# A change to a kernel

A Trainium2 kernel in raw Bass. Each change is traced through the code before it is run; then its result is given, and at the end why.

## The inputs

From the reference program:

~~~python
kernel_name = 'mk_seq_postln_d1_jaxref_r8_0a2040'
~~~

The reference program's inputs, by name, type and shape:

~~~text
L0_attn_x: float32 [8, 512, 128]
L0_attn_wq: float32 [128, 128]
L0_attn_w_down: float32 [128, 64]
L0_attn_wk_up: float32 [64, 128]
L0_attn_wv_up: float32 [64, 128]
L0_attn_wo: float32 [128, 128]
L0_ffn_norm_weight: float32 [128]
L0_ffn_router_w: float32 [8, 128]
L0_ffn_sw1: float32 [128, 512]
L0_ffn_sb1: float32 [512]
L0_ffn_sw2: float32 [512, 128]
L0_ffn_sb2: float32 [128]
L0_ffn_ew1: float32 [8, 128, 512]
L0_ffn_eb1: float32 [8, 512]
L0_ffn_ew2: float32 [8, 512, 128]
L0_ffn_eb2: float32 [8, 128]
~~~

## The kernel

This version passes the check below. Parts that the changes do not touch are left out, as marked.

~~~python
from contextlib import ExitStack
import numpy as np
import concourse.bass as bass
from concourse import mybir
F32 = mybir.dt.float32
BF16 = mybir.dt.bfloat16
F32R = mybir.dt.float32r
U32 = mybir.dt.uint32
ACT = mybir.ActivationFunctionType
ALU = mybir.AluOpType
AXIS_X = mybir.AxisListType.X
P = 128
N_HEAD = 16
PAGE = 32
ROPE_THETA = 10000.0
TOPK = 2
LN_EPS = 1e-5
RMS_EPS = 1e-8
TOPK_EPS = 1e-6
HALF = 64
PARTS = 3
TERMS = [(0, 1), (1, 0), (0, 0), (2, 0), (0, 2), (1, 1)]
COPIES = [[slice(0, 5, 2), slice(1, 6, 4), slice(3, 4)], [slice(1, 4), slice(0, 6, 5), slice(4, 5)]]
MASK_BIG = -1.0e38
class Engine:
    def __init__(self, engine):
        self.engine, self.past = engine, {}
    def wait_ge(self, sem, value):
        if value > self.past.get(sem.name, 0):
            self.past[sem.name] = value
            self.engine.wait_ge(sem, value)
def due(starts, step, offset=0):
    of = lambda b: offset if isinstance(offset, int) else offset[max(0, b + 3 - len(starts))]
    return [b for b, first in starts.items() if first + of(b) == step]
def build(nc, x, xT_in, wq2, w_downT, wkv_up, wo, norm_weight, router_wT, sw1, sw2, sb2, b1T_in,
          ew1, ew2, eb2, rope_cos, rope_sin, stack_rows, identb_in, ident_in,
          before_in, prior_in, region_in, thresholds_in, upto_in, tile_index_in, token_in, out):
    B, T, E = x.shape
    L = w_downT.shape[0]
    D = E // N_HEAD
    NE, _, H = ew1.shape
    assert E == P and D == 8 and T == 512
    QT = T // P
    NT = B * QT
    HT = H // P
    NP = N_HEAD // 2
    GH = 4
    NG = N_HEAD // GH
    PPB = P // PAGE
    N_MASK = QT * (PPB - 1)
    ROWS_CONST = PARTS + N_MASK
    ROW_TERM = PARTS
    ROW_MASK = ROW_TERM + D * len(TERMS)
    DEPTH = ROW_MASK + N_MASK
    assert DEPTH <= HALF
    SCALE = 1.0 / float(np.sqrt(D))
    VW = 32
    PAIR = 2 * D
    SLOTS = 10
    LAG = 34
    NSTACK = 3
    FT = 2 * P
    ROWS = NT * P + FT
    N_TILES = NT * P * TOPK // FT + NE - 1
    MAX_E_TILES = NT * P // FT
    NPROB = 12
    N_SHARED = NT // 2
    FINAL = [(b, b + 2) for b in range(0, B - 2, 2)] + [(B - 2, B - 1), (B - 1, B)]
    ROW_W = E + 4
    GROUPS = B * NG
    PER_B = NG * SLOTS
    PER_H = PER_B // 2
    STEPS = GROUPS * SLOTS + LAG + 10
    PROJECT = [{b: PER_B * b - (63 if b else 51) for b in range(B)}, {b: PER_B * b - (63 if b else 90) for b in range(B)}]
    FOLD = PROJECT[1][0] + 6
    FIRST = FOLD
    LOADS = [{b: PER_B * b - (23 if b else 32) for b in range(B)}, {b: PER_B * b - (23 if b else 51) for b in range(B)}]
    TOKENS = {b: PER_B * b + 64 for b in range(B)}
    WEIGHTS = {f: PER_B * 7 + (4 if f < 3 else 24 if f in (3, NE) else 44) for f in range(NE + 1)}
    MAXIMA = {(b, half): PER_B * b + PER_H * (half + 1) for b in range(B) for half in range(2)}
    VALUES = {b: PER_B * b + 12 for b in range(B)}
    FINISH = {b: PER_B * (b + 2) for b in range(B)}
    SPLIT = {f: STEPS + 7 * f + (2 if f else -6) for f in range(NE + 1)}
    SHARED = {m: STEPS + 7 * m for m in range(N_SHARED)}
    PLAIN, COS, SWAPPED, SIN = (0, 12), (2, 14), (2, 15), (4, 17)
    ROPE, HIGH, REST1, MID, LOW, STORE = (5, 19), (8, 23), (10, 25), (11, 26), (12, 27), (18, 38)
    HEADS, SHARES_OF = ((4, 4, 0), (6, 6, 1)), (8, 8, 2)
    ATTN_T, ATTN_T_OUT, WO, ADD = (14, 14, 5), (16, 16, 6), (24, 24, 12), (26, 26, 13)
    STATS, AGGR, NORM, XN = ((27, 27, 14), (28, 28, 14)), (30, 30, 15), (46, 46, 16), (55, 55, 17)
    XN_T, XN_T_OUT, XN_LO = (66, 60, 40), (68, 61, 41), (84, 66, 43)
    ROUTER, GATE, TOKEN = (76, 66, 47), (77, 67, 48), (73, 62, 45)
    SIGMOID, ABOVE, EQUAL = ((83, 68, 49), (84, 68, 49)), (85, 69, 50), (86, 69, 50)
    TIES, SUM, ORDER, CHOOSE = (87, 70, 51), (89, 70, 51), (90, 71, 52), (91, 71, 52)
    PICK, SHARES, RANK = ((92, 72, 53), (93, 72, 53)), ((94, 73, 54), (95, 73, 54)), (96, 74, 55)
    AHEAD, ROWS_OF, ROW, META = (98, 75, 56), ((102, 76, 57), (103, 76, 57)), (104, 77, 58), (105, 77, 58)
    SCATTER = [(106 + 2 * n, 80 + 4 * n, 59 + 2 * n) for n in range(TOPK * QT)]
    PLAN = FINISH[B - 1] + META[2] + 1
    LAST = SHARED[N_SHARED - 1] + 10
# ... lines 99 to 139 left out
    with ctx:
        def sb(name, shape, dt=F32, side="left"):
            return ctx.enter_context(nc.sbuf_tensor(name, shape, dt, side=side))
        def sem(name):
            return ctx.enter_context(nc.semaphore(name))
        psum = ctx.enter_context(nc.psum_tensor("psum", [P, 8, 512], F32))
        EXP_BANKS, MAX_BANKS, PV_BANK, MISC_BANKS = (0, 1, 2), (3, 4), 5, (6, 7)
        x_tok = sb("x_tok", [P, NT, E])
        ident = sb("ident", [P, P])
        ident_bf = sb("ident_bf", [P, P], BF16)
        wq_sb = sb("wq_sb", [P, 2, E])
        wkv_sb = sb("wkv_sb", [P, 3, E])
        wo_sb = sb("wo_sb", [P, E])
        nw_col = sb("nw_col", [P, 1])
        rwT_raw, rwT = sb("rwT_raw", [P, NE]), sb("rwT", [P, NE])
        b1T = sb("b1T", [P, (NE + 1) * HT])
        b2_rows = sb("b2_rows", [P, NE + 1, E])
        token = sb("token", [P, NT])
        pad = sb("pad", [P, FT // P, ROW_W])
        spill = sb("spill", [P, 3, FT // P])
        prior, ones = sb("prior", [P, P], BF16), sb("ones", [P, P], BF16)
        region = sb("region", [P, NE])
        filled = sb("filled", [P, NE])
        thresholds = sb("thresholds", [P, NE, MAX_E_TILES])
# ... lines 164 to 166 left out
        minus_half = sb("minus_half", [P, 2 * QT])
        before = sb("before", [P, NE, NE], BF16)
        W = H + HT * E
        Q_WORDS = K_WORDS = NP * T // 2
        S_WORDS = Q_WORDS + K_WORDS
        recycled = sb("recycled", [P, max(2 * S_WORDS, (NE + 1) * W)])
        w_sb = recycled[:, 0:(NE + 1) * W].rearrange("p (f w) -> p f w", w=W)
        FIRST_FFNS = S_WORDS // W
# ... lines 175 to 184 left out
        xn = [sb(f"xn{i}", [P, QT, ROW_W]) for i in range(3)]
# ... lines 186 to 197 left out
        def asb(name, shape, dt=F32):
            return att.enter_context(nc.sbuf_tensor(name, shape, dt))
# ... lines 200 to 206 left out
        V_BLOCK = GH * VW + PAIR
# ... lines 208 to 242 left out
        f_stats = sb("f_stats", [P, 2, QT, 6])
        f_moments = sb("f_moments", [P, NT, 2])
        f_rstd = sb("f_rstd", [P, NT])
        f_shift = sb("f_shift", [P, NT])
        y_pair = recycled[:, 0:B * TOPK * QT * E].rearrange("p (b k q e) -> p b k q e", b=B, k=TOPK, q=QT)
        scr_qk = nc.dram_tensor("scr_qk", [B, 2, 2, len(TERMS), HALF, T], BF16, kind="Internal").ap()
        xs_dram = nc.dram_tensor("xs_dram", [NE * ROWS + FT, ROW_W], F32, kind="Internal").ap()
        ys_dram = nc.dram_tensor("ys_dram", [TOPK * NT * P + 3 * FT, E], F32, kind="Internal").ap()
        scr_m = nc.dram_tensor("scr_m", [B, 2, PARTS * N_HEAD // 2, T], BF16, kind="Internal").ap()
# ... lines 252 to 274 left out
        s_regend, s_pad, s_padtile, s_token = sem("region_end"), sem("pad"), sem("pad_tile"), sem("token")
        s_spill = sem("spill")
        s_xs = [sem(f"xs_in{i}") for i in range(3)]
        s_ys = [sem(f"ys_out{i}") for i in range(3)]
        s_turn, s_xhi, s_xlo, s_w1, s_w2 = (sem(n) for n in ("x_turned", "x_hi", "x_lo", "w1", "w2"))
        s_hid, s_g, s_o, s_y = sem("hid"), sem("g"), sem("o"), sem("y")
        s_meta, s_ready = sem("y_meta"), sem("y_ready")
        s_bias, s_ysum, s_comb = sem("bias"), sem("y_sum"), sem("combined")
        s_yin = [sem(f"y_in{b}") for b in range(B)]
        s_fvar, s_frstd, s_final, s_out = sem("f_var"), sem("f_rstd"), sem("final"), sem("out")
        pe, act, dve, pool, sp = (Engine(e) for e in (nc.tensor, nc.scalar, nc.vector, nc.gpsimd, nc.sync))
        N_LATE = 16 * 14
        N_ROWS = 16 * 6
        N_STORE = 16 * 2 * PARTS
        def pool_did(*key):
            return s_pool, pooled[key] + 1
        def first_did(job, s):
            return s_first, 4 * (1 - s) + ("rope", "rest1", "mid", "low").index(job) + 1
        def spare_bank(key):
            return psum[:, MISC_BANKS[spare[key] % 2], :]
        def full(key):
            return s_full[spare[key] % 2], spare[key] // 2 + 1
        def freed(key):
            return s_free[spare[key] % 2], spare[key] // 2 + 1
        def bank_before(key):
            return s_free[spare[key] % 2], spare[key] // 2
        def load_of(b, half):
            return 16 * (6, 4)[half] * (b // NSTACK + 1)
        def maxima_of(b, half):
            return 32 * (2 * (b // NSTACK) + half + 1)
        def probs_at(G, s):
            return (G * SLOTS + s) % NPROB
        PV_PIECES = [(0, 0, 2 * P), (0, 2 * P, T), (1, P, 5 * P // 2), (1, 5 * P // 2, T), (3, 3 * P, T), (2, 2 * P, T)]
        def pv_of_slot(G, s):
            return 6 * G + (2 if s < GH else 5 if s < 2 * GH else 6)
        def exp_plan(g, s):
            if s < GH:
                return [(g * GH + (s ^ 1), 0, 0)]
            if s < 2 * GH:
                return [(g * GH + (s - GH ^ 1), 1, 0), (g * GH + (s - GH ^ 1), 3, 3 * P)]
            return [(g * GH + (2 * GH + 1 - s) + 2 * i, 2, 2 * P * i) for i in range(2)]
        def max_plan(g, s):
            if s < GH:
                return [(g * GH + s, 3, 0)]
            if s < 2 * GH:
                return [(g * GH + s - GH, 2, 0), (g * GH + s - GH, 0, 3 * P)]
            return [(g * GH + (s - 2 * GH) + 2 * i, 1, 2 * P * i) for i in range(2)]
        def scores_at(step):
            return (*divmod(step - LAG, SLOTS), *divmod(step, SLOTS))
        pair_of = lambda m: slice(2 * m, 2 * m + 2)
        rows_of = lambda dram, first: dram[bass.ds(first, FT), :].rearrange("(j p) e -> p j e", p=P)
        def after_attention(engine):
            engine.wait_ge(*full(("rank", B - 1)))
            engine.wait_ge(*freed(("router", B - 1)))
            engine.wait_ge(s_rows, B)
            engine.wait_ge(*pool_did("xn_lo", B - 1))
            engine.wait_ge(s_outT, GROUPS // 2)
        def sync_program():
            dma = nc.sync.dma_start
            def load_xT(b):
                dma(xT[b % NSTACK][:, :], xT_in[b]).then_inc(s_xT[b % NSTACK], 16)
            def place_rows(i):
                bf = lambda s, first, n: (stack_rows[s, first:first + n, :].bitcast(BF16).unsqueeze(1)
                                          .broadcast_to([n, NP, T]))
                for hp in range(2):
                    r = HALF * hp
                    dma(k_stack[i][r:r + PARTS, :, :], bf(1, 0, PARTS)).then_inc(s_rows_in[i], 16)
                    dma(k_stack[i][r + ROW_MASK:r + DEPTH, :, :], bf(1, PARTS, N_MASK)).then_inc(s_rows_in[i], 16)
                    dma(q_stack[i][r + ROW_MASK:r + DEPTH, :, :], bf(0, PARTS, N_MASK)).then_inc(s_rows_in[i], 16)
            def load_first_rows(b):
                i = b % NSTACK
                if b >= NSTACK:
                    sp.wait_ge(s_exp_full, PER_B * (b - NSTACK + 1))
                for hp in range(2):
                    dma(q_stack[i][HALF * hp:HALF * hp + PARTS, :, :],
                        stack_rows[0, 0:PARTS, :].bitcast(BF16).unsqueeze(1).broadcast_to([PARTS, NP, T])
                        ).then_inc(s_stack[0][i], 16)
            def load_stack(b, s, half):
                i = b % NSTACK
                heads = slice(half * NP // 2, (half + 1) * NP // 2)
                sp.wait_ge(s_store[s], N_STORE * (b + 1))
                for hp in range(2):
                    r = HALF * hp + ROW_TERM
                    dma((q_stack, k_stack)[s][i][r:r + D * len(TERMS), heads, :],
                        scr_qk[b, s, hp].rearrange("n (d j) t -> (n d) j t", d=D)[:, heads, :]
                        ).then_inc(s_stack[half][i], 16)
            def load_weights(f):
                w1, w2 = (sw1, sw2) if f == 0 else (ew1[f - 1], ew2[f - 1])
                dma(w_sb[:, f, 0:H], w1).then_inc(s_weights, 16)
                dma(w_sb[:, f, H:W].rearrange("p (t o) -> p t o", o=E),
                    w2.rearrange("(t p) o -> p t o", p=P)).then_inc(s_weights, 16)
# ... lines 366 to 374 left out
            for step in range(FIRST, LAST):
                for b, half in due(MAXIMA, step, 3):
                    sp.wait_ge(*freed(("maxima", b, half)))
                    dma(scr_m[b, half], mT[half][:, :]).then_inc(s_mst[half], 16)
                    sp.wait_ge(s_mst[half], 16 * (b + 1))
                    sp.wait_ge(s_max, PER_B * b + PER_H * (half + 1))
                    for hp in range(2):
                        dma(q_stack[b % NSTACK][HALF * hp:HALF * hp + PARTS, 4 * half:4 * half + 4, :],
                            scr_m[b, half].rearrange("(c j h) t -> h c j t", c=PARTS, h=2)[hp]
                            ).then_inc(s_mld[b % NSTACK], 16)
                for s in range(2):
                    for b in due(PROJECT[s], step, STORE[s]):
                        for c, job in enumerate(("high", "mid", "low")):
                            if c == 0:
                                sp.wait_ge(s_high[s], b + 1)
                            else:
                                sp.wait_ge(*pool_did(job, b, s) if b else first_did(job, s))
                            for hp in range(2):
                                rows = slice(HALF * hp, HALF * (hp + 1))
# ... lines 394 to 403 left out
                for b in due(VALUES, step, 2):
                    if b + NSTACK < B:
                        sp.wait_ge(*full(("values", b)))
                        load_xT(b + NSTACK)
                if step == LOADS[0][0] + 1:
                    place_rows(1)
                    load_xT(2)
                if step == PER_H + 5:
                    dma(ident[:, :], ident_in).then_inc(s_late, 16)
                    for dst, src in ((wo_sb[:, :], wo), (nw_col[:, :], norm_weight.rearrange("(p a) -> p a", a=1)),
                                     (rwT_raw[:, :], router_wT), (b1T[:, :], b1T_in),
                                     (b2_rows[:, 0, :],
                                      sb2.rearrange("(a n) -> a n", a=1).broadcast_to([P, E])),
                                     (b2_rows[:, 1:, :], eb2.unsqueeze(0).broadcast_to([P, NE, E])),
                                     (token[:, :], token_in), (before[:, :, :], before_in.bitcast(BF16)),
                                     (prior[:, :], prior_in.bitcast(BF16)), (region[:, :], region_in),
                                     (thresholds[:, :, :], thresholds_in), (upto[:, :, :], upto_in),
                                     (tile_index[:, :, :], tile_index_in)):
                        dma(dst, src).then_inc(s_late, 16)
                if step == PER_B + 5:
                    place_rows(2)
# ... lines 425 to 427 left out
                for f, first in WEIGHTS.items():
                    if step == first:
                        sp.wait_ge(s_exp_full, PER_B * (B - 1 if FIRST_FFNS <= f < 2 * FIRST_FFNS else B - 2))
                        load_weights(f)
            sp.wait_ge(s_padtile, 1)
            dma(rows_of(xs_dram, NE * ROWS), pad[:, :, :]).then_inc(s_pad, 16)
            sp.wait_ge(s_regend, 1)
            for e_ in range(NE):
                first = nc.sync.value_load(region_end[0:1, e_:e_ + 1], min_val=0, max_val=NE * ROWS - FT)
                dma(rows_of(xs_dram, first), pad[:, :, :]).then_inc(s_pad, 16)
            after_attention(sp)
            for u in range(N_TILES):
                sp.wait_ge(s_table, 1)
                row = nc.sync.value_load(table[0:1, 1, u:u + 1], min_val=0, max_val=NE * ROWS)
                sp.wait_ge(s_pad, 16 * (NE + 1))
                for i in range(3):
                    sp.wait_ge(s_scatter[i], 16 * TOPK * QT * len(range(i, B, 3)))
                sp.wait_ge(s_turn, u - 2)
                sp.wait_ge(s_meta, 5 * (u - 2))
                dma(x_in[u % 3][:, :, :], rows_of(xs_dram, row)).then_inc(s_xs[u % 3], 16)
            for r in range(3):
                sp.wait_ge(s_ys[r], 16 * 2 * len(range(r, N_TILES, 3)))
            sp.wait_ge(s_o, N_SHARED + N_TILES)
            sp.wait_ge(s_w2, N_TILES)
            sp.wait_ge(s_wlo, NE + 1)
            for b in range(B):
                for k in range(TOPK):
                    first = k * NT * P + b * T
                    dma(y_pair[:, b, k, :, :],
                        ys_dram[first:first + T, :].rearrange("(q p) e -> p q e", p=P)).then_inc(s_yin[b], 16)
            out_v = out.rearrange("b (q p) e -> b p q e", p=P)
            for b in range(B):
                sp.wait_ge(s_final, QT * (b + 1))
                dma(out_v[b], x_tok[:, b * QT:(b + 1) * QT, :]).then_inc(s_out, 16)
            sp.wait_ge(s_out, 16 * B)
        def tensor_program():
            mm, turn = nc.tensor.matmul, nc.tensor.transpose
            def exp_scores(G, s, i):
                b, g = divmod(G, NG)
# ... lines 467 to 514 left out
            def hidden(n, w, xh, xl):
                for i in range(2):
                    bank = psum[:, (2 * n + i) % 4, :]
                    pe.wait_ge(s_g, 2 * (n - 2) + i + 1)
                    for c in range(2):
                        at = slice((2 * i + c) * P, (2 * i + c + 1) * P)
                        dst = bank[:, c * FT:(c + 1) * FT]
                        mm(dst, w[:, 0, at], xh, start=True, stop=False)
                        mm(dst, w[:, 0, at], xl, start=False, stop=False)
                        ins = mm(dst, w[:, 1, at], xh, start=False, stop=True)
                    ins.then_inc(s_hid, 1)
            def project_out(n, w2):
                bank = psum[:, 4 + n % 2, :]
                pe.wait_ge(s_g, 2 * n + 2)
                pe.wait_ge(s_y, n - 1)
                for j in range(2):
                    for t4 in range(HT):
                        ins = mm(bank[:, j * P:(j + 1) * P], g_f[n % 2][:, t4, j * P:(j + 1) * P], w2[:, t4, :],
                                 start=(t4 == 0), stop=(t4 == HT - 1))
                ins.then_inc(s_o, 1)
# ... lines 535 to 646 left out
            for i in range(-1, N_TILES + 1):
                if i + 1 < N_TILES:
                    u = i + 1
                    bank = psum[:, 6 + u % 2, :]
                    pe.wait_ge(s_xs[u % 3], 16 * (u // 3 + 1))
                    pe.wait_ge(s_xlo, u - 1)
                    turn(bank[:, 0:P], x_in[u % 3][:, 0, 0:E], ident[:, :])
                    turn(bank[:, P:2 * P], x_in[u % 3][:, 1, 0:E], ident[:, :]).then_inc(s_turn, 1)
                if 0 <= i < N_TILES:
                    pe.wait_ge(s_xlo, i + 1)
                    pe.wait_ge(s_w1, i + 1)
                    hidden(N_SHARED + i, w1_cur[i % 2], x_hi[i % 2][:, :], x_lo[i % 2][:, :])
                if 0 <= i - 1:
                    pe.wait_ge(s_w2, i)
                    project_out(N_SHARED + i - 1, w2_cur[(i - 1) % 2])
        def scalar_program():
            activate = nc.scalar.activation
            def relu(n, bias):
                for t4 in range(HT):
                    k, c = divmod(t4, 2)
                    act.wait_ge(s_hid, 2 * n + k + 1)
                    act.wait_ge(s_o, n - 1)
                    ins = activate(g_f[n % 2][:, t4, :], psum[:, (2 * n + k) % 4, c * FT:(c + 1) * FT],
                                   ACT.Relu, bias=bias(t4))
                    if c == 1:
                        ins.then_inc(s_g, 1)
            for step in range(FIRST, LAST):
                X, sx, M, s = scores_at(step)
# ... lines 675 to 681 left out
                if sx == 4 and 1 <= X <= GROUPS and X % 2 == 0:
                    b, a = divmod(X // 2 - 1, 2)
                    act.wait_ge(s_pv, 6 * X)
                    if b >= 1:
                        act.wait_ge(*full(("heads", b - 1, 1)))
                    activate(outT[:, a, :], psum[:, PV_BANK, :], ACT.Copy).then_inc(s_outT, 1)
                for b, half in due(MAXIMA, step, 3):
                    act.wait_ge(*full(("maxima", b, half)))
# ... lines 690 to 693 left out
                for b in due(VALUES, step, 2):
# ... lines 695 to 697 left out
                    activate(v_of[b % 2][:, :, :, :, 0:D],
                             spare_bank(("values", b)).rearrange("p (q b i d) -> p q b i d", q=2 * QT, b=2, d=D),
                             ACT.Copy).then_inc(freed(("values", b))[0], 1)
                if step == FOLD + 1:
                    act.wait_ge(*full(("fold", 0)))
                    activate(wkv_sb[:, :, :].rearrange("p k e -> p (k e)"), spare_bank(("fold", 0))[:, 0:3 * E], ACT.Copy
                             ).then_inc(freed(("fold", 0))[0], 1)
                for s_ in range(2):
                    for b in due(PROJECT[s_], step, SIN[s_]):
                        if b == 0:
                            continue
                        act.wait_ge(*full(("swapped", b, s_)))
                        act.wait_ge(*pool_did("rest1", b - 1, s_) if b != 1 else first_did("rest1", s_))
                        activate(turned[s_][:, :], spare_bank(("swapped", b, s_)), ACT.Copy
                                 ).then_inc(freed(("swapped", b, s_))[0], 1)
                    for b in due(PROJECT[s_], step, HIGH[s_]):
                        act.wait_ge(*pool_did("rope", b, s_) if b else first_did("rope", s_))
                        act.wait_ge(s_store[s_], N_STORE * b)
                        activate(parts[s_][:, 0, :], turned[s_][:, :], ACT.Copy).then_inc(s_high[s_], 1)
                for b in due(FINISH, step, ATTN_T_OUT):
                    act.wait_ge(*full(("attnT", b)))
                    if b >= 1:
                        act.wait_ge(*full(("wo", b - 1)))
                    activate(attnT[:, :], spare_bank(("attnT", b)), ACT.Copy).then_inc(freed(("attnT", b))[0], 1)
                for b in due(FINISH, step, XN_T_OUT):
                    act.wait_ge(*full(("xnT", b)))
                    if b >= 1:
                        act.wait_ge(*pool_did("xn_lo", b - 1))
                    activate(xnT[:, :], spare_bank(("xnT", b)), ACT.Copy)
                    activate(xnT_hi[:, b * QT:(b + 1) * QT, :].rearrange("p q t -> p (q t)"),
                             spare_bank(("xnT", b)), ACT.Copy).then_inc(freed(("xnT", b))[0], 1)
                for b in due(FINISH, step, TOKEN):
                    act.wait_ge(s_late, N_LATE)
                    act.wait_ge(s_scatter[b % 3], 16 * TOPK * QT * (b // 3))
                    activate(xn[b % 3][:, :, E + 1], token[:, b * QT:(b + 1) * QT], ACT.Copy).then_inc(s_token, 1)
                for b in due(FINISH, step, GATE):
                    act.wait_ge(*full(("router", b)))
                    if b:
                        act.wait_ge(s_route, 19 * (b - 1) + 10)
                    activate(gate[:, :, :].rearrange("p q n -> p (q n)"),
                             spare_bank(("router", b))[:, 0:QT * NE], ACT.Exp, scale=-1.0
                             ).then_inc(freed(("router", b))[0], 1)
                for f in due(SPLIT, step):
# ... lines 741 to 745 left out
                    for s_ in range(2):
                        act.wait_ge(s_store[s_], N_STORE * B)
                    activate(w1_split[:, f, 0, :], w_sb[:, f, 0:H], ACT.Copy, scale=nw_col[:, 0:1]).then_inc(s_whi, 1)
                for m in due(SHARED, step, 1):
                    relu(m, lambda t4: b1T[:, t4:t4 + 1])
            after_attention(act)
            act.wait_ge(s_table, 1)
            for i in range(-1, N_TILES):
                if i + 1 < N_TILES:
                    u = i + 1
                    act.wait_ge(s_turn, u + 1)
                    act.wait_ge(s_hid, 2 * (N_SHARED + u - 1))
                    activate(x_hi[u % 2][:, :], psum[:, 6 + u % 2, 0:FT], ACT.Copy).then_inc(s_xhi, 1)
                if 0 <= i:
                    expert = nc.scalar.value_load(table[0:1, 0, i:i + 1], min_val=0, max_val=NE - 1)
                    relu(N_SHARED + i, lambda t4: b1T[:, bass.ds((expert + 1) * HT + t4, 1)])
            for b in range(B):
                act.wait_ge(s_frstd, 2 * [first <= b < last for first, last in FINAL].index(True) + 2)
                for t in range(b * QT, (b + 1) * QT):
                    activate(x_tok[:, t, :], x_tok[:, t, :], ACT.Identity, bias=f_shift[:, t:t + 1],
                             scale=f_rstd[:, t:t + 1]).then_inc(s_final, 1)
        def vector_program():
            v = nc.vector
            def plan_tiles():
                dve.wait_ge(*pool_did("xn_lo", B - 1))
                dve.wait_ge(s_outT, GROUPS // 2)
                dve.wait_ge(*freed(("rank", B - 1)))
                v.tensor_copy(region_end[:, :], filled[:, :]).then_inc(s_regend, 1)
                v.tensor_tensor(cum[:, :], filled[:, :], region[:, :], ALU.subtract).then_inc(s_plan, 1)
                dve.wait_ge(s_plan, 1)
                v.tensor_tensor(over[:, :, :], cum[:, :].unsqueeze(2).broadcast_to([P, NE, MAX_E_TILES]),
                                thresholds[:, :, :], ALU.is_gt).then_inc(s_plan, 1)
                dve.wait_ge(s_plan, 2)
                v.tensor_reduce(n_tiles[:, :], over[:, :, :], AXIS_X, ALU.add).then_inc(s_plan, 1)
                dve.wait_ge(s_plan, 3)
                v.tensor_tensor(cum_all[:, :, :], n_tiles[:, :].unsqueeze(1).broadcast_to([P, NE, NE]),
                                upto[:, :, :], ALU.mult).then_inc(s_plan, 1)
                dve.wait_ge(s_plan, 4)
                v.tensor_reduce(cum[:, :], cum_all[:, :, :], AXIS_X, ALU.add).then_inc(s_plan, 1)
                per_tile = lambda a: a[:, :].unsqueeze(1).broadcast_to([P, N_TILES, NE])
                dve.wait_ge(s_plan, 5)
                v.tensor_tensor(passed[:, :, :], tile_index[:, :, :], per_tile(cum), ALU.is_ge).then_inc(s_plan, 1)
                dve.wait_ge(s_plan, 6)
                v.tensor_tensor(passed_n[:, :, :], passed[:, :, :], per_tile(n_tiles), ALU.mult).then_inc(s_plan, 1)
                dve.wait_ge(s_plan, 7)
                v.tensor_reduce(t_before[:, :], passed_n[:, :, :], AXIS_X, ALU.add).then_inc(s_plan, 1)
                v.tensor_reduce(t_expert[:, :], passed[:, :, :], AXIS_X, ALU.add).then_inc(s_plan, 1)
                dve.wait_ge(s_plan, 9)
                v.tensor_tensor(t_before[:, :], tile_index[:, :, 0], t_before[:, :], ALU.subtract).then_inc(s_plan, 1)
                v.tensor_scalar(t_row[:, :], t_expert[:, :], float(ROWS), None, ALU.mult).then_inc(s_plan, 1)
                dve.wait_ge(s_plan, 11)
                v.scalar_tensor_tensor(out=t_row[:, :], in0=t_before[:, :], scalar=float(FT), in1=t_row[:, :],
                                       op0=ALU.mult, op1=ALU.add).then_inc(s_plan, 1)
                v.tensor_scalar(table[:, 0, :], t_expert[:, :], float(NE - 1), None, ALU.min).then_inc(s_plan, 1)
                dve.wait_ge(s_plan, 12)
                v.tensor_scalar(table[:, 1, :], t_row[:, :], float(NE * ROWS), None, ALU.min).then_inc(s_table, 1)
            for step in range(FIRST, LAST):
                if step == FINISH[0] - 4:
# ... lines 804 to 1003 left out
            for i in range(-1, N_TILES + 2):
# ... lines 1005 to 1018 left out
                if i + 1 < N_TILES:
                    u = i + 1
                    dve.wait_ge(s_xhi, u + 1)
                    dve.wait_ge(s_hid, 2 * (N_SHARED + u - 1))
                    v.tensor_tensor(x_lo[u % 2][:, :], psum[:, 6 + u % 2, 0:FT], x_hi[u % 2][:, :].bitcast(F32),
                                    ALU.subtract).then_inc(s_xlo, 1)
                if 0 <= i - 2:
                    u, n = i - 2, N_SHARED + i - 2
                    dve.wait_ge(s_y, n + 1)
                    v.tensor_tensor(y_out[u % 3][:, :, :], y_out[u % 3][:, :, :],
                                    y_share[u % 3][:, :].unsqueeze(2).broadcast_to([P, 2, E]), ALU.mult
                                    ).then_inc(s_ready, 1)
                if 0 <= i < N_TILES:
                    u = i
                    dve.wait_ge(s_o, N_SHARED + u - 1)
                    v.tensor_copy(w2_cur[u % 2][:, :, :],
                                  w_sb[:, bass.ds(expert[u] + 1, 1), H:W].squeeze(1)
# ... lines 1036 to 1045 left out
                    v.scalar_tensor_tensor(out=y_row_f[:, :], in0=second[:, :], scalar=float(NT * P),
                                           in1=x_meta(1), op0=ALU.mult, op1=ALU.add).then_inc(s_meta, 1)
                    v.tensor_tensor(y_share[u % 3][:, :], second[:, :], x_meta(3), ALU.mult).then_inc(s_meta, 1)
                    dve.wait_ge(s_meta, 5 * u + 2)
                    dve.wait_ge(s_spill, 1)
                    v.tensor_tensor(y_row[u % 3][:, :], y_row_f[:, :], spill[:, u % 3, :], ALU.min
                                    ).then_inc(s_meta, 1)
                    dve.wait_ge(s_meta, 5 * u + 3)
                    v.tensor_tensor(y_share[u % 3][:, :], y_share[u % 3][:, :], x_meta(2), ALU.add
                                    ).then_inc(s_meta, 1)
            tiles_of = lambda b: slice(b * QT, (b + 1) * QT)
            for i in range(B + 1):
                if i < B:
                    dve.wait_ge(s_bias, i + 1)
                    dve.wait_ge(s_ysum, i + 1)
                    v.tensor_tensor(x_tok[:, tiles_of(i), :], x_tok[:, tiles_of(i), :], y_pair[:, i, 0, :, :],
                                    ALU.add).then_inc(s_comb, 1)
                if 0 <= i - 1:
                    b = i - 1
                    dve.wait_ge(s_comb, 9 * b + 1)
                    for j in range(QT):
                        v.bn_stats(f_stats[:, b % 2, j, :], x_tok[:, b * QT + j, :]).then_inc(s_comb, 1)
                    dve.wait_ge(s_comb, 9 * b + 5 + (i < B))
                    for j in range(QT):
                        v.bn_aggr(f_moments[:, b * QT + j, :], f_stats[:, b % 2, j, :]).then_inc(s_comb, 1)
                    dve.wait_ge(s_comb, 9 * b + 9 + (i < B))
                    v.tensor_scalar(f_rstd[:, tiles_of(b)], f_moments[:, tiles_of(b), 1], LN_EPS, None, ALU.add)
                    v.tensor_scalar(f_shift[:, tiles_of(b)], f_moments[:, tiles_of(b), 0], -1.0, None, ALU.mult
                                    ).then_inc(s_fvar, 1)
        def gpsimd_program():
            g = nc.gpsimd
            for i in range(2):
                pool.wait_ge(s_pool, 2 * i)
                g.memset(v_aug[i][:, :, :], 0.0).then_inc(s_pool, 1)
                pool.wait_ge(s_pool, 2 * i + 1)
                g.memset(v_of[i][:, :, :, :, D:D + 1], 1.0).then_inc(s_pool, 1)
            pool.wait_ge(s_pool, 4)
            g.memset(minus_half[:, :], -0.5).then_inc(s_pool, 1)
            for step in range(FIRST, LAST):
                for s_ in range(2):
                    for b in due(PROJECT[s_], step, ROPE[s_]):
# ... lines 1087 to 1090 left out
                        pool.wait_ge(s_rope_in, 32)
                        g.tensor_tensor(turned[s_][:, :], turned[s_][:, :], sin_sb[:, :], ALU.mult).then_inc(s_pool, 1)
                    for b in due(PROJECT[s_], step, ROPE[s_]):
                        if b == 0:
                            continue
                        pool.wait_ge(s_pool, pooled["rope", b, s_])
                        pool.wait_ge(*freed(("plain", b, s_)))
                        g.tensor_tensor(turned[s_][:, :], turned[s_][:, :], raw[s_][:, :], ALU.add).then_inc(s_pool, 1)
                    for b in due(PROJECT[s_], step, REST1[s_]):
                        if b == 0:
# ... lines 1101 to 1116 left out
                for b in due(FINISH, step, NORM):
# ... lines 1118 to 1135 left out
                    pool.wait_ge(s_pool, pooled["norm", b, 5 + QT])
                    g.tensor_tensor(rms[:, :], rms[:, :], minus_half[:, 0:QT], ALU.pow).then_inc(s_pool, 1)
                for b in due(FINISH, step, XN):
                    pool.wait_ge(s_pool, pooled["xn", b])
                    pool.wait_ge(s_scatter[b % 3], 16 * TOPK * QT * (b // 3))
                    g.tensor_tensor(xn[b % 3][:, :, 0:E], x_tok[:, b * QT:(b + 1) * QT, :],
                                    rms[:, :].unsqueeze(2).broadcast_to([P, QT, E]), ALU.mult).then_inc(s_pool, 1)
                for b in due(FINISH, step, XN_LO):
                    flat = lambda a: a[:, b * QT:(b + 1) * QT, :].rearrange("p q t -> p (q t)")
# ... lines 1145 to 1148 left out
                for n in range(TOPK * QT):
                    for b in due(FINISH, step, SCATTER[n]):
                        j, k = divmod(n, TOPK)
                        pool.wait_ge(s_rows, b + 1)
                        pool.wait_ge(s_token, b + 1)
                        if B - 3 <= b < B - 1:
                            ended = sum(1 for first in SHARED.values() if first + 9 < step)
                            if ended:
                                pool.wait_ge(s_y, ended)
                        g.indirect_dma_start(
                            xs_dram, bass.IndirectOffsetOnAxis(row_of[:, k, b * QT + j:b * QT + j + 1], 0),
                            xn[b % 3][:, j, :], None).then_inc(s_scatter[b % 3], 16)
            for u in range(N_TILES):
                pool.wait_ge(s_ready, u + 1)
                pool.wait_ge(s_meta, 5 * u + 5)
                for j in range(2):
                    g.indirect_dma_start(ys_dram, bass.IndirectOffsetOnAxis(y_row[u % 3][:, j:j + 1], 0),
                                         y_out[u % 3][:, j, :], None).then_inc(s_ys[u % 3], 16)
                if u < B:
                    pool.wait_ge(s_pool, len(pooled))
                    pool.wait_ge(s_bias, u)
                    pool.wait_ge(s_y, N_SHARED)
                    g.tensor_tensor(x_tok[:, u * QT:(u + 1) * QT, :], x_tok[:, u * QT:(u + 1) * QT, :],
                                    b2_rows[:, 0:1, :].broadcast_to([P, QT, E]), ALU.add).then_inc(s_bias, 1)
            def sum_rows(b):
                pool.wait_ge(s_yin[b], 16 * TOPK)
                g.tensor_tensor(y_pair[:, b, 0, :, :], y_pair[:, b, 0, :, :], y_pair[:, b, 1, :, :], ALU.add
                                ).then_inc(s_ysum, 1)
            summed = 0
            for n, (first, last) in enumerate(FINAL):
                for b in range(summed, min(last + 3, B)):
                    sum_rows(b)
                summed = min(last + 3, B)
                of = slice(first * QT, last * QT)
                pool.wait_ge(s_fvar, last)
                pool.wait_ge(s_frstd, 2 * n)
                g.tensor_tensor(f_rstd[:, of], f_rstd[:, of], minus_half[:, 0:(last - first) * QT], ALU.pow
                                ).then_inc(s_frstd, 1)
                pool.wait_ge(s_frstd, 2 * n + 1)
                g.tensor_tensor(f_shift[:, of], f_shift[:, of], f_rstd[:, of], ALU.mult).then_inc(s_frstd, 1)
        sync_program()
        tensor_program()
        scalar_program()
        vector_program()
        gpsimd_program()
_INS = ["L0_attn_x", "L0_attn_xT", "L0_attn_wq2", "L0_attn_w_downT", "L0_attn_wkv_up", "L0_attn_wo",
        "L0_ffn_norm_weight", "L0_ffn_router_wT", "L0_ffn_sw1", "L0_ffn_sw2", "L0_ffn_sb2", "L0_ffn_b1T",
        "L0_ffn_ew1", "L0_ffn_ew2", "L0_ffn_eb2"]
def columns(E):
    pair, half, d = np.meshgrid(np.arange(N_HEAD // 2), np.arange(2), np.arange(E // N_HEAD), indexing="ij")
    return (pair * 2 * (E // N_HEAD) + half * (E // N_HEAD) + d).transpose(1, 2, 0).ravel()
def laid_out(inputs):
    x, wq, wk, wo = (inputs[f"L0_attn_{n}"] for n in ("x", "wq", "wk_up", "wo"))
    E = x.shape[2]
    cols = columns(E)
    rows = wo.reshape(2, 2, 4, E // N_HEAD, E).transpose(0, 2, 1, 3, 4).reshape(E, E)
# ... lines 1205 to 1214 left out
def shape_constants(T, E, n_expert, n_token):
    D = E // N_HEAD
# ... lines 1217 to 1229 left out
            start = tile * P
            mask_q.append(np.where((t >= start) & (t < start + page * PAGE), MASK_BIG, 0.0))
            mask_k.append(((t >= start + page * PAGE) & (t < start + (page + 1) * PAGE)) * 1.0)
    stack_rows = bf16(np.stack([np.concatenate([np.zeros((PARTS, T)), mask_q]),
                                np.concatenate([-np.ones((PARTS, T)), mask_k])]))
    e = np.arange(n_expert)
    n_rows = n_token + 2 * P
    wide = lambda a: np.ascontiguousarray(np.broadcast_to(a.astype(np.float32), (P,) + a.shape))
    prior = bf16(np.triu(np.ones((P, P)), 1))
    n_tiles = n_token * TOPK // (2 * P) + n_expert - 1
    thresholds = np.broadcast_to(2 * P * np.arange(n_token // (2 * P)), (n_expert, n_token // (2 * P)))
    tile_index = np.broadcast_to(np.arange(n_tiles)[:, None], (n_tiles, n_expert))
    return [rope_cos, rope_sin, stack_rows, bf16(np.eye(P)), np.eye(P, dtype=np.float32), bf16(wide(e[None, :] < e[:, None])),
            prior, wide(e * n_rows), wide(thresholds), wide(e[None, :] <= e[:, None]), wide(tile_index),
            np.arange(n_token, dtype=np.float32).reshape(-1, P).T]
def kernel(**inputs):
    import numpy as _np
    import concourse.bacc as _bacc
    from concourse import mybir as _mybir
    from concourse.bass_utils import run_bass_kernel_spmd as _run
    nc = _bacc.Bacc("TRN2", target_bir_lowering=False, num_devices=1)
    arrays, args = {}, []
    def give(name, a):
        a = _np.ascontiguousarray(a)
        arrays[name] = a
        args.append(nc.dram_tensor(name, a.shape, _mybir.dt.from_np(a.dtype), kind="ExternalInput").ap())
    given = laid_out(inputs)
    for name in _INS:
        give(f"in_{name}", given[name])
    B, T, E = inputs["L0_attn_x"].shape
    for i, a in enumerate(shape_constants(T, E, inputs["L0_ffn_ew1"].shape[0], B * T)):
        give(f"const_{i}", a)
    args.append(nc.dram_tensor("out", (B, T, E), F32, kind="ExternalOutput").ap())
    build(nc, *args)
    r = _run(nc, [arrays], core_ids=[0])
    return r.results[0]["out"]
~~~

## The check

Each version is built for the chip and then run in the instruction-level simulator with its race detector on. The run must end, and the outputs must be finite and agree with the reference within bounds. A version can fail by a data race, a semaphore race, a deadlock, NaN or inf, wrong values, a read of memory that it has not written, or a refusal by the build. The simulator fills memory that was never written with NaN and refuses most reads of bytes that still belong to an earlier tile. The race detector takes semaphore waits and drains, with what follows from them, as order. Queue order serves between TensorE's matmuls and transposes, except in the row-tile case below; on another engine it does not order a compute instruction's write after an earlier compute instruction's read, whatever the distance. It also counts as data races, when nothing orders them, two engines on one PSUM bank and 32-partition quadrant, reads included; two matmuls from different row tiles of one tiling mode into one bank and quadrant; and two Pool instructions in which different Q7 cores both read or both write the same 16 partitions, the cores being counted from each operand's start partition. A wait on an engine's compute instruction covers its earlier compute instructions. Most reads of SBUF or PSUM bytes last written under another tensor's name are refused, padding included.

## Change 1, to the kernel above

~~~diff
--- before.py
+++ after.py
@@ -65,7 +65,6 @@
     MAX_E_TILES = NT * P // FT
     NPROB = 12
     N_SHARED = NT // 2
-    FINAL = [(b, b + 2) for b in range(0, B - 2, 2)] + [(B - 2, B - 1), (B - 1, B)]
     ROW_W = E + 4
     GROUPS = B * NG
     PER_B = NG * SLOTS
@@ -154,7 +153,7 @@
         rwT_raw, rwT = sb("rwT_raw", [P, NE]), sb("rwT", [P, NE])
         b1T = sb("b1T", [P, (NE + 1) * HT])
         b2_rows = sb("b2_rows", [P, NE + 1, E])
-        token = sb("token", [P, NT])
+        token, home = sb("token", [P, FT // P]), sb("home", [P, NT])
         pad = sb("pad", [P, FT // P, ROW_W])
         spill = sb("spill", [P, 3, FT // P])
         prior, ones = sb("prior", [P, P], BF16), sb("ones", [P, P], BF16)
@@ -280,10 +279,10 @@
         s_hid, s_g, s_o, s_y = sem("hid"), sem("g"), sem("o"), sem("y")
         s_meta, s_ready = sem("y_meta"), sem("y_ready")
         s_bias, s_ysum, s_comb = sem("bias"), sem("y_sum"), sem("combined")
-        s_yin = [sem(f"y_in{b}") for b in range(B)]
-        s_fvar, s_frstd, s_final, s_out = sem("f_var"), sem("f_rstd"), sem("final"), sem("out")
+        s_yin = [[sem(f"y_in{b}_{k}") for k in range(TOPK)] for b in range(B)]
+        s_fvar, s_frstd, s_final, s_final_v, s_out = (sem(n) for n in ("f_var", "f_rstd", "final", "final_v", "out"))
         pe, act, dve, pool, sp = (Engine(e) for e in (nc.tensor, nc.scalar, nc.vector, nc.gpsimd, nc.sync))
-        N_LATE = 16 * 14
+        N_LATE = 16 * 15
         N_ROWS = 16 * 6
         N_STORE = 16 * 2 * PARTS
         def pool_did(*key):
@@ -323,6 +322,12 @@
             return (*divmod(step - LAG, SLOTS), *divmod(step, SLOTS))
         pair_of = lambda m: slice(2 * m, 2 * m + 2)
         rows_of = lambda dram, first: dram[bass.ds(first, FT), :].rearrange("(j p) e -> p j e", p=P)
+        ACT_TILES = QT // 2
+        def ended_tiles(b):
+            return QT * (b + 1) if b < B - 1 else QT * (B - 1) + ACT_TILES
+        def final_tiles(b, first, last):
+            bank = (6, 7, 0, 1, 2, 3, 4, 5)[0 if b == B - 1 and first >= ACT_TILES else b]
+            return psum[:, bank, first * E:last * E]
         def after_attention(engine):
             engine.wait_ge(*full(("rank", B - 1)))
             engine.wait_ge(*freed(("router", B - 1)))
@@ -415,7 +420,7 @@
                                      (b2_rows[:, 0, :],
                                       sb2.rearrange("(a n) -> a n", a=1).broadcast_to([P, E])),
                                      (b2_rows[:, 1:, :], eb2.unsqueeze(0).broadcast_to([P, NE, E])),
-                                     (token[:, :], token_in), (before[:, :, :], before_in.bitcast(BF16)),
+                                     (token[:, :], token_in[:, 0:FT // P]), (home[:, :], token_in[:, FT // P:]), (before[:, :, :], before_in.bitcast(BF16)),
                                      (prior[:, :], prior_in.bitcast(BF16)), (region[:, :], region_in),
                                      (thresholds[:, :, :], thresholds_in), (upto[:, :, :], upto_in),
                                      (tile_index[:, :, :], tile_index_in)):
@@ -454,10 +459,12 @@
                 for k in range(TOPK):
                     first = k * NT * P + b * T
                     dma(y_pair[:, b, k, :, :],
-                        ys_dram[first:first + T, :].rearrange("(q p) e -> p q e", p=P)).then_inc(s_yin[b], 16)
+                        ys_dram[first:first + T, :].rearrange("(p q) e -> p q e", q=QT)).then_inc(s_yin[b][k], 16)
             out_v = out.rearrange("b (q p) e -> b p q e", p=P)
             for b in range(B):
-                sp.wait_ge(s_final, QT * (b + 1))
+                sp.wait_ge(s_final, ended_tiles(b))
+                if b == B - 1:
+                    sp.wait_ge(s_final_v, QT - ACT_TILES)
                 dma(out_v[b], x_tok[:, b * QT:(b + 1) * QT, :]).then_inc(s_out, 16)
             sp.wait_ge(s_out, 16 * B)
         def tensor_program():
@@ -659,6 +666,34 @@
                 if 0 <= i - 1:
                     pe.wait_ge(s_w2, i)
                     project_out(N_SHARED + i - 1, w2_cur[(i - 1) % 2])
+            def add_tokens(b, first, last):
+                mm(final_tiles(b, first, last), ident[:, :],
+                   x_tok[:, b * QT + first:b * QT + last, :].rearrange("p q e -> p (q e)"), start=True, stop=False,
+                   skip_group_check=True)
+            def add_rows(b, k, first, last):
+                return mm(final_tiles(b, first, last), ident[:, :],
+                          y_pair[:, b, k, first:last, :].rearrange("p q e -> p (q e)"), start=False,
+                          stop=(k == TOPK - 1), skip_group_check=True)
+            pe.wait_ge(s_xlo, N_TILES)
+            pe.wait_ge(s_bias, B)
+            for b in range(B):
+                if b >= 2:
+                    pe.wait_ge(s_g, 2 * (N_SHARED + N_TILES))
+                if b >= 6:
+                    pe.wait_ge(s_y, N_SHARED + N_TILES)
+                add_tokens(b, 0, QT if b < B - 1 else ACT_TILES)
+            for b in range(B):
+                if b == B - 1:
+                    pe.wait_ge(s_final, QT)
+                    add_tokens(b, ACT_TILES, QT)
+                for k in range(TOPK):
+                    pe.wait_ge(s_yin[b][k], 16)
+                    if b < B - 1:
+                        ins = add_rows(b, k, 0, QT)
+                    else:
+                        add_rows(b, k, 0, ACT_TILES)
+                        ins = add_rows(b, k, ACT_TILES, QT)
+                ins.then_inc(s_ysum, 1)
         def scalar_program():
             activate = nc.scalar.activation
             def relu(n, bias):
@@ -729,7 +764,7 @@
                 for b in due(FINISH, step, TOKEN):
                     act.wait_ge(s_late, N_LATE)
                     act.wait_ge(s_scatter[b % 3], 16 * TOPK * QT * (b // 3))
-                    activate(xn[b % 3][:, :, E + 1], token[:, b * QT:(b + 1) * QT], ACT.Copy).then_inc(s_token, 1)
+                    activate(xn[b % 3][:, :, E + 1], home[:, b * QT:(b + 1) * QT], ACT.Copy).then_inc(s_token, 1)
                 for b in due(FINISH, step, GATE):
                     act.wait_ge(*full(("router", b)))
                     if b:
@@ -760,10 +795,11 @@
                     expert = nc.scalar.value_load(table[0:1, 0, i:i + 1], min_val=0, max_val=NE - 1)
                     relu(N_SHARED + i, lambda t4: b1T[:, bass.ds((expert + 1) * HT + t4, 1)])
             for b in range(B):
-                act.wait_ge(s_frstd, 2 * [first <= b < last for first, last in FINAL].index(True) + 2)
-                for t in range(b * QT, (b + 1) * QT):
-                    activate(x_tok[:, t, :], x_tok[:, t, :], ACT.Identity, bias=f_shift[:, t:t + 1],
-                             scale=f_rstd[:, t:t + 1]).then_inc(s_final, 1)
+                act.wait_ge(s_frstd, 2 * b + 2)
+                for j in range(QT if b < B - 1 else ACT_TILES):
+                    t = b * QT + j
+                    activate(x_tok[:, t, :], final_tiles(b, j, j + 1), ACT.Identity,
+                             bias=f_shift[:, t:t + 1], scale=f_rstd[:, t:t + 1]).then_inc(s_final, 1)
         def vector_program():
             v = nc.vector
             def plan_tiles():
@@ -1054,24 +1090,24 @@
                     v.tensor_tensor(y_share[u % 3][:, :], y_share[u % 3][:, :], x_meta(2), ALU.add
                                     ).then_inc(s_meta, 1)
             tiles_of = lambda b: slice(b * QT, (b + 1) * QT)
-            for i in range(B + 1):
-                if i < B:
-                    dve.wait_ge(s_bias, i + 1)
-                    dve.wait_ge(s_ysum, i + 1)
-                    v.tensor_tensor(x_tok[:, tiles_of(i), :], x_tok[:, tiles_of(i), :], y_pair[:, i, 0, :, :],
-                                    ALU.add).then_inc(s_comb, 1)
-                if 0 <= i - 1:
-                    b = i - 1
-                    dve.wait_ge(s_comb, 9 * b + 1)
-                    for j in range(QT):
-                        v.bn_stats(f_stats[:, b % 2, j, :], x_tok[:, b * QT + j, :]).then_inc(s_comb, 1)
-                    dve.wait_ge(s_comb, 9 * b + 5 + (i < B))
-                    for j in range(QT):
-                        v.bn_aggr(f_moments[:, b * QT + j, :], f_stats[:, b % 2, j, :]).then_inc(s_comb, 1)
-                    dve.wait_ge(s_comb, 9 * b + 9 + (i < B))
-                    v.tensor_scalar(f_rstd[:, tiles_of(b)], f_moments[:, tiles_of(b), 1], LN_EPS, None, ALU.add)
-                    v.tensor_scalar(f_shift[:, tiles_of(b)], f_moments[:, tiles_of(b), 0], -1.0, None, ALU.mult
-                                    ).then_inc(s_fvar, 1)
+            for b in range(B):
+                dve.wait_ge(s_ysum, b + 1)
+                if b >= 2:
+                    dve.wait_ge(s_comb, 8 * (b - 1))
+                for j in range(QT):
+                    v.bn_stats(f_stats[:, b % 2, j, :], final_tiles(b, j, j + 1)).then_inc(s_comb, 1)
+                dve.wait_ge(s_comb, 8 * b + 4)
+                for j in range(QT):
+                    v.bn_aggr(f_moments[:, b * QT + j, :], f_stats[:, b % 2, j, :]).then_inc(s_comb, 1)
+                dve.wait_ge(s_comb, 8 * b + 8)
+                v.tensor_scalar(f_rstd[:, tiles_of(b)], f_moments[:, tiles_of(b), 1], LN_EPS, None, ALU.add)
+                v.tensor_scalar(f_shift[:, tiles_of(b)], f_moments[:, tiles_of(b), 0], -1.0, None, ALU.mult
+                                ).then_inc(s_fvar, 1)
+            for j in range(ACT_TILES, QT):
+                t = (B - 1) * QT + j
+                dve.wait_ge(s_frstd, 2 * B - 1)
+                v.tensor_scalar(x_tok[:, t, :], final_tiles(B - 1, j, j + 1), f_moments[:, t, 0:1],
+                                f_rstd[:, t:t + 1], ALU.subtract, ALU.mult).then_inc(s_final_v, 1)
         def gpsimd_program():
             g = nc.gpsimd
             for i in range(2):
@@ -1170,21 +1206,11 @@
                     pool.wait_ge(s_y, N_SHARED)
                     g.tensor_tensor(x_tok[:, u * QT:(u + 1) * QT, :], x_tok[:, u * QT:(u + 1) * QT, :],
                                     b2_rows[:, 0:1, :].broadcast_to([P, QT, E]), ALU.add).then_inc(s_bias, 1)
-            def sum_rows(b):
-                pool.wait_ge(s_yin[b], 16 * TOPK)
-                g.tensor_tensor(y_pair[:, b, 0, :, :], y_pair[:, b, 0, :, :], y_pair[:, b, 1, :, :], ALU.add
-                                ).then_inc(s_ysum, 1)
-            summed = 0
-            for n, (first, last) in enumerate(FINAL):
-                for b in range(summed, min(last + 3, B)):
-                    sum_rows(b)
-                summed = min(last + 3, B)
-                of = slice(first * QT, last * QT)
-                pool.wait_ge(s_fvar, last)
-                pool.wait_ge(s_frstd, 2 * n)
-                g.tensor_tensor(f_rstd[:, of], f_rstd[:, of], minus_half[:, 0:(last - first) * QT], ALU.pow
-                                ).then_inc(s_frstd, 1)
-                pool.wait_ge(s_frstd, 2 * n + 1)
+            for b in range(B):
+                of = slice(b * QT, (b + 1) * QT)
+                pool.wait_ge(s_fvar, b + 1)
+                g.tensor_tensor(f_rstd[:, of], f_rstd[:, of], minus_half[:, 0:QT], ALU.pow).then_inc(s_frstd, 1)
+                pool.wait_ge(s_frstd, 2 * b + 1)
                 g.tensor_tensor(f_shift[:, of], f_shift[:, of], f_rstd[:, of], ALU.mult).then_inc(s_frstd, 1)
         sync_program()
         tensor_program()
@@ -1233,6 +1259,8 @@
     stack_rows = bf16(np.stack([np.concatenate([np.zeros((PARTS, T)), mask_q]),
                                 np.concatenate([-np.ones((PARTS, T)), mask_k])]))
     e = np.arange(n_expert)
+    n = np.arange(n_token)
+    rows = np.arange(2 * P).reshape(2, P)
     n_rows = n_token + 2 * P
     wide = lambda a: np.ascontiguousarray(np.broadcast_to(a.astype(np.float32), (P,) + a.shape))
     prior = bf16(np.triu(np.ones((P, P)), 1))
@@ -1241,7 +1269,7 @@
     tile_index = np.broadcast_to(np.arange(n_tiles)[:, None], (n_tiles, n_expert))
     return [rope_cos, rope_sin, stack_rows, bf16(np.eye(P)), np.eye(P, dtype=np.float32), bf16(wide(e[None, :] < e[:, None])),
             prior, wide(e * n_rows), wide(thresholds), wide(e[None, :] <= e[:, None]), wide(tile_index),
-            np.arange(n_token, dtype=np.float32).reshape(-1, P).T]
+            np.concatenate([rows.T, (n // T * T + n % P * (T // P) + n % T // P).reshape(-1, P).T], 1).astype(np.float32)]
 def kernel(**inputs):
     import numpy as _np
     import concourse.bacc as _bacc
~~~

### Trace

1. Hunks in order.
- `FINAL` removed.
- `token` shrinks to [P, 2]; new `home` [P, NT].
- `s_yin` becomes one semaphore per (b, k); new `s_final_v`; `N_LATE` = 16*15.
- New `ACT_TILES` = 2, `ended_tiles`, `final_tiles` (a PSUM bank per batch).
- Late loads: `token_in` split into `token` and `home`.
- `y_pair` load reads "(p q) e"; the output DMA waits on `ended_tiles(b)` and `s_final_v`.
- TensorE: identity matmuls sum `x_tok` and both `y_pair` rows into PSUM, increment `s_ysum`.
- ScalarE: the token id comes from `home`; the final normalisation reads PSUM.
- VectorE: `bn_stats` from PSUM; the last two tiles are normalised on VectorE.
- GpSimd: `sum_rows` removed; rstd and shift per batch.
- Host: new constant columns.

2. Sizes. `PER_B * 7` in `WEIGHTS` and the eight-entry bank tuple point to B = 8, QT = 4, NT = 32. Banks: b = 0..7 take 6, 7, 0, 1, 2, 3, 4, 5; batch 7, tiles 2 and 3, take bank 6, columns 256..511. Four tiles are 512 fp32, one bank.

3. `N_LATE`. `ident` plus the 13 listed loads gave 14; `home` makes 15 on the same `s_late`. The ScalarE copy from `home` stands behind `act.wait_ge(s_late, N_LATE)`. The count agrees.

4. Row mapping. Token n = b*T + q*P + p gets home row b*T + p*4 + q (`n % P * (T // P) + n % T // P`). The load "(p q) e -> p q e" puts row p*4 + q on partition p, tile q, which matches `x_tok`. The first two constant columns are `rows.T` = j*128 + p, the same values the old `token[:, 0:2]` held. The remaining readers of `token` are left out. Semaphores grow by 9.

5. Is each bank free before `add_tokens`? Banks 6, 7: `pe.wait_ge(s_xlo, N_TILES)` covers the last VectorE read, which itself waited on `s_xhi`, the ScalarE read. Banks 0..3 (b = 2..5): `s_g >= 2*(N_SHARED+N_TILES)` covers the last relu. Banks 4, 5 (b = 6, 7): `s_y >= N_SHARED+N_TILES`. `x_tok` is complete by `s_bias >= B`; the bias add waited on `s_y >= N_SHARED`. The three waits on `s_xlo`, `s_g` and `s_y` close their banks.

6. Accumulation flags. The Trainium skill, PSUM — Partial Sum Buffer, states that a starting matmul clears the written bits of its whole bank. Each batch has its own bank and one start. Batch 7: bank 5 holds only columns 0..255, started once. Bank 6 is restarted after `pe.wait_ge(s_final, QT)`, when ScalarE has read all four tiles of batch 0; those activations waited `s_frstd >= 2`, which follows `s_fvar >= 1`, which follows batch 0's `bn_stats`. Both readers of bank 6 are done. The rows then add on bits set by the start.

7. `y_pair` writes into `recycled` keep their waits (`s_o`, `s_w2`, `s_wlo`), and each matmul waits `s_yin[b][k] >= 16` on a semaphore with one DMA. Ordered.

8. Does ScalarE overwrite `x_tok` under a TensorE read? ScalarE writes batch b after `s_frstd >= 2b+2`, which follows `s_ysum >= b+1`, a matmul later than all first-loop `add_tokens`. The late `add_tokens(7, 2, 4)` reads tiles 30, 31; VectorE writes them after `s_ysum >= 8`. No overlap is left open.

9. Two engines on one bank? ScalarE reads bank b after VectorE's statistics of b, by the chain in step 6; VectorE meanwhile reads another bank. For batch 7, ScalarE reads bank 5 while VectorE reads bank 6; ScalarE's reads of bank 6 precede `s_final >= 4`, hence `s_ysum >= 8`, hence VectorE's reads. Clean.

10. VectorE counts. Each batch adds 8 to `s_comb`. b = 0: waits 4, 8. b = 2: waits 8 (already passed), 20, 24. The reuse of `f_stats[:, 0]` at b = 2 follows batch 0's `bn_aggr` through the wait at 8. Each increment group is fenced by a wait on its own total. The final `tensor_scalar` has one PSUM tensor input and two fp32 SBUF pointer scalars, and computes (x − mean)*rstd; `s_frstd >= 15` is batch 7's pow. GpSimd reads `f_rstd` alongside, read against read in SBUF.

11. Deadlock? TensorE's wait `s_final >= 4` needs batch 0 only, whose `s_ysum` came earlier. `ended_tiles(7)` = 28 + 2 = 30; ScalarE increments 7*4 + 2 = 30. `s_final_v` reaches 2. Every wait is reachable.

12. The removed GpSimd block carried `pool.wait_ge(s_frstd, 2 * n)` before each pow; the new loop drops it. Trace on GpSimd:
- b = 0: wait `s_fvar >= 1`; pow0 (+1); wait `s_frstd >= 1`; mult0 (+1).
- b = 1: wait `s_fvar >= 2`; pow1 (+1); wait `s_frstd >= 3`; mult1.
Is pow1 ordered after mult0? `s_fvar >= 2` comes from VectorE batch 1, which waits on `s_ysum >= 2` and its own `s_comb`, never on `s_frstd`. TensorE's only dependence on `s_final` is at b = 7. So nothing waits on mult0 before pow1 issues.

13. Data between them: mult0 touches columns 0..3 of `f_shift` and `f_rstd`, pow1 columns 4..7 of `f_rstd`; every operand starts at partition 0, so the same cores serve the same partitions. No data race there.

14. The semaphore. ScalarE waits `s_frstd >= 2b+2`, for b = 0 the value 2, meant as pow0 + mult0. With no wait between mult0 and pow1, the value 2 could be read as pow0 + pow1, after which ScalarE would take `f_shift[:, 0:4]` as bias unscaled. The Trainium skill, GPSIMD Engine Reference, warns that consecutive Pool instructions are no barrier between cores, but each core takes instruction N+1 only after its share of N, and an instruction completes when all eight cores are done; pow1 thus cannot finish before every core has done its share of mult0. The check also states that a wait on an engine's compute instruction covers its earlier compute instructions. Both increments come from the same engine, so the value 2 covers mult0. The printed passing code shows the same form on VectorE (`s_plan`: two increments issued, then `wait_ge(s_plan, 12)` with a 13th pending) and that form rests on this rule. The wait at 15 on VectorE is met by pow7, with mult6 earlier on the same engine. The suspicion closes, with less margin than the others.

15. Legality. fp32 matmul with `ident` stationary and a 512-column moving operand fits one bank; `project_out`-style starts are used. On `skip_group_check` and on reading `recycled` as `y_pair` the tensor name is unchanged, and the Trainium skill does not say anything on that flag.

16. Weighing. No fault follows on every schedule. The riskiest new access is the restart of bank 6 for batch 7, closed by `pe.wait_ge(s_final, QT)`; the residual risks are the dropped `s_frstd` wait (a semaphore race if the detector treats Pool increments as unordered) and the left-out readers of `token`. The forecast is a pass.

Verdict before the run: it passes the check (chance of passing: 70 in 100).

### Result

The version passed the check. It also gave the right result on a Trainium2 chip.

## Why change 1 passed

A near version failed with a data race:

~~~text
PsumBankConflict: PSUM bank conflict (core 0): Activation READ(psum) and the earlier DVE READ(psum) both use PSUM bank 5, partitions 0-31, and nothing orders them: the earlier instruction is DVE instruction #1237 and engine Activation is only synchronized with DVE instructions through #1235.
[cut]
~~~

From that version to this one (the hunks that bear on the fault; one other is left out):

~~~diff
--- before.py
+++ after.py
@@ -326,6 +326,7 @@
         def ended_tiles(b):
             return QT * (b + 1) if b < B - 1 else QT * (B - 1) + ACT_TILES
-        def final_bank(b):
-            return psum[:, (6, 7, 0, 1, 2, 3, 4, 5)[b], :]
+        def final_tiles(b, first, last):
+            bank = (6, 7, 0, 1, 2, 3, 4, 5)[0 if b == B - 1 and first >= ACT_TILES else b]
+            return psum[:, bank, first * E:last * E]
         def after_attention(engine):
             engine.wait_ge(*full(("rank", B - 1)))
@@ -666,19 +667,31 @@
                     pe.wait_ge(s_w2, i)
                     project_out(N_SHARED + i - 1, w2_cur[(i - 1) % 2])
-            flat = lambda a: a.rearrange("p q e -> p (q e)")
+            def add_tokens(b, first, last):
+                mm(final_tiles(b, first, last), ident[:, :],
+                   x_tok[:, b * QT + first:b * QT + last, :].rearrange("p q e -> p (q e)"), start=True, stop=False,
+                   skip_group_check=True)
+            def add_rows(b, k, first, last):
+                return mm(final_tiles(b, first, last), ident[:, :],
+                          y_pair[:, b, k, first:last, :].rearrange("p q e -> p (q e)"), start=False,
+                          stop=(k == TOPK - 1), skip_group_check=True)
+            pe.wait_ge(s_xlo, N_TILES)
+            pe.wait_ge(s_bias, B)
             for b in range(B):
-                pe.wait_ge(s_xlo, N_TILES)
-                pe.wait_ge(s_bias, B)
                 if b >= 2:
                     pe.wait_ge(s_g, 2 * (N_SHARED + N_TILES))
                 if b >= 6:
                     pe.wait_ge(s_y, N_SHARED + N_TILES)
-                mm(final_bank(b), ident[:, :], flat(x_tok[:, b * QT:(b + 1) * QT, :]), start=True, stop=False,
-                   skip_group_check=True)
+                add_tokens(b, 0, QT if b < B - 1 else ACT_TILES)
             for b in range(B):
+                if b == B - 1:
+                    pe.wait_ge(s_final, QT)
+                    add_tokens(b, ACT_TILES, QT)
                 for k in range(TOPK):
                     pe.wait_ge(s_yin[b][k], 16)
-                    ins = mm(final_bank(b), ident[:, :], flat(y_pair[:, b, k, :, :]), start=False,
-                             stop=(k == TOPK - 1), skip_group_check=True)
+                    if b < B - 1:
+                        ins = add_rows(b, k, 0, QT)
+                    else:
+                        add_rows(b, k, 0, ACT_TILES)
+                        ins = add_rows(b, k, ACT_TILES, QT)
                 ins.then_inc(s_ysum, 1)
         def scalar_program():
@@ -786,5 +799,5 @@
                 for j in range(QT if b < B - 1 else ACT_TILES):
                     t = b * QT + j
-                    activate(x_tok[:, t, :], final_bank(b)[:, j * E:(j + 1) * E], ACT.Identity,
+                    activate(x_tok[:, t, :], final_tiles(b, j, j + 1), ACT.Identity,
                              bias=f_shift[:, t:t + 1], scale=f_rstd[:, t:t + 1]).then_inc(s_final, 1)
         def vector_program():
@@ -1094,5 +1107,5 @@
                 t = (B - 1) * QT + j
                 dve.wait_ge(s_frstd, 2 * B - 1)
-                v.tensor_scalar(x_tok[:, t, :], final_bank(B - 1)[:, j * E:(j + 1) * E], f_moments[:, t, 0:1],
+                v.tensor_scalar(x_tok[:, t, :], final_tiles(B - 1, j, j + 1), f_moments[:, t, 0:1],
                                 f_rstd[:, t:t + 1], ALU.subtract, ALU.mult).then_inc(s_final_v, 1)
         def gpsimd_program():
~~~

The weakest place is the last batch, normalised by two engines at once. With `B = 8` (inferred from the eight-entry bank tuple), ScalarE takes tiles 0 and 1 after `act.wait_ge(s_frstd, 2 * b + 2)`, value 16; VectorE takes tiles 2 and 3 after `dve.wait_ge(s_frstd, 2 * B - 1)`, value 15. Neither group waits on the other.

In the near version `final_bank(7)` gave both engines bank 5. The message shows this: "Activation READ(psum)" against "DVE READ(psum)", bank 5, with Activation synchronized only through #1235. DVE #1237 is likely one of the two closing `tensor_scalar` reads, which follow the `s_fvar` increment.

The rule comes from the message and from the Trainium skill, PSUM — Partial Sum Buffer: two engines on one bank and quadrant collide, reads included and at disjoint columns, with an error and wrong data on trn2.

Here `0 if b == B - 1 and first >= ACT_TILES else b` in `final_tiles` moves tiles 2 and 3 to bank 6. That bank held batch 0, so `pe.wait_ge(s_final, QT)` stands before `add_tokens(b, ACT_TILES, QT)`: ScalarE's four reads of batch 0 have ended, and through `s_frstd` and `s_fvar` so have that batch's `bn_stats`. No run of a version without that wait is shown.

The trace in hindsight. Step 9 decided it: ScalarE on bank 5, VectorE on bank 6 for batch 7; step 6 closed the restart of bank 6. The counts hold: 15 late loads, `ended_tiles(7)` = 30, waits of 15 and 16. Step 2 inferred B = 8. Step 4 left the readers of `token` open, and step 5 took the reader of banks 4 and 5 behind `s_y` from left-out lines; step 14 leaned partly on the `s_plan` form. The pass settles, for the check, the `token` readers, `skip_group_check` and the dropped `pool.wait_ge(s_frstd, 2 * n)`.

To carry over. When a change splits the reading of one PSUM result between ScalarE and VectorE with no wait between them, check that their parts lie in different banks or quadrants, since disjoint columns are not enough. If a bank is borrowed for this, find the wait that puts the starting matmul after every earlier reader of that bank.
